# A change to a kernel

A Trainium2 kernel in raw Bass. Each change is traced through the code before it is run; then its result is given, and at the end why.

## The inputs

From the reference program:

~~~python
kernel_name = 'mk_seq_postln_d1_jaxref_r4_8f460c'
~~~

The reference program's inputs, by name, type and shape:

~~~text
L0_attn_x: float32 [1, 4096, 256]
L0_attn_Wd_q_w: float32 [256, 128]
L0_attn_Wd_q_b: float32 [128]
L0_attn_Wu_q_w: float32 [128, 256]
L0_attn_Wu_q_b: float32 [256]
L0_attn_Wq_r_w: float32 [128, 256]
L0_attn_Wq_r_b: float32 [256]
L0_attn_Wk_r_w: float32 [256, 256]
L0_attn_Wk_r_b: float32 [256]
L0_attn_Wd_kv_w: float32 [256, 128]
L0_attn_Wd_kv_b: float32 [128]
L0_attn_Wu_k_w: float32 [128, 256]
L0_attn_Wu_k_b: float32 [256]
L0_attn_Wu_v_w: float32 [128, 256]
L0_attn_Wu_v_b: float32 [256]
L0_attn_Wo_w: float32 [256, 256]
L0_attn_Wo_b: float32 [256]
L0_ffn_weight_int8: int8 [256, 256]
L0_ffn_weight_scale: float32 [256, 1]
L0_ffn_bias: float32 [256]
~~~

## The kernel

This version passes the check below. Parts that the changes do not touch are left out, as marked.

~~~python
import numpy as np
import concourse.bass as bass
from concourse import mybir
from contextlib import ExitStack
S = 4096
D = 256
DQ = 128
H = 16
HD = D // H
EPS = 1e-5
SCALE = 1.0 / float(np.sqrt(np.float32(H + DQ + DQ)))
CH = 512
NCH = S // CH
HALF = S // 2
TH = HALF // 128
NT = 2 * H
PAIRS = NT // 2
KT = S // 128
QB = HALF // CH
BATCHES1 = ((TH, 22), (22, 28), (28, KT))
BATCHES2 = ((0, 12), (12, 22), (22, KT))
UPPER = KT // 2
BY_VECTOR = (15, 30, 31)
ORDER = [(kt, j) for n in range(14) for j in range(QB) for kt in (n, UPPER + n)] + [(14, j) for j in range(QB)]
assert len(ORDER) == (KT - len(BY_VECTOR)) * QB
SLOT_BANKS = ((0, 4), (4, 2))
D_BANK, OT = 6, 7
UNIT_BLOCKS = sum(n for _, n in SLOT_BANKS)
UNITS = 4
RING = UNITS * UNIT_BLOCKS
def make_groups():
    groups = []
    for par in range(2):
        left = list(ORDER)
        while left:
            n = SLOT_BANKS[len(groups) % 2][1]
            groups.append((par, left[:n]))
            left = left[n:]
    return groups
GROUPS = make_groups()
NG = len(GROUPS)
CYCLES = 2 * len(BY_VECTOR)
STEPS_A_CYCLE = NG // CYCLES
assert NG % 2 == 0 and NG == CYCLES * STEPS_A_CYCLE
BLOCK_STEPS = (0, 3, 6, 9)
AHEAD = 2
def group_place(g):
    return g // 2 % UNITS * UNIT_BLOCKS + g % 2 * SLOT_BANKS[0][1]
PLACE = {(par, kt, j): group_place(g) + n for g, (par, blocks) in enumerate(GROUPS) for n, (kt, j) in enumerate(blocks)}
def make_values():
    ready = []
    for g, (par, blocks) in enumerate(GROUPS):
        ready += [(g, par, kt) for kt, j in blocks if [b for b in ORDER if b[0] == kt][-1] == (kt, j)]
    for c in range(CYCLES):
        ready.append((STEPS_A_CYCLE * c + 6, c // len(BY_VECTOR), BY_VECTOR[c % len(BY_VECTOR)]))
    at = [[] for _ in range(NG)]
    earliest = 3
    for par in range(2):
        step = earliest
        for g, _, kt in sorted(r for r in ready if r[1] == par):
            step = max(step, g)
            at[min(step, NG - 1)].append((par, kt))
            step += 1
        earliest = step + 2
    return at
VALUES = make_values()
VALUE_ORDER = [v for at in VALUES for v in at]
assert [par for par, _ in VALUE_ORDER] == [0] * KT + [1] * KT
def value_count(par, kt):
    return VALUE_ORDER.index((par, kt)) + 1
def group_needs(g):
    mine = {group_place(g) + n for n in range(len(GROUPS[g][1]))}
    need = None
    for back in range(1, 2 * NG):
        pair, other = divmod(g - back, NG)
        par, blocks = GROUPS[other]
        for n, (kt, _) in enumerate(blocks):
            if group_place(other) + n in mine:
                mine.discard(group_place(other) + n)
                count = 2 * KT * pair + value_count(par, kt)
                need = count if need is None else max(need, count)
        if not mine:
            return need
    raise AssertionError
HK = 3 * HD
PROJECT_PAIR = 9
STATS_PAIR = 10
NORM_PAIR = 11
KR = 6 * HD
KM = KR + 3
K_SCALE = 2.0 ** 6
Q_SCALE = float(np.float32(SCALE / np.log(2.0) * 2.0 ** 8))
UNIT = 2.0 ** 14
EXP_SCALE = float(np.float32(np.log(2.0) / UNIT))
SHIFT_K = -(2.0 ** 7)
LOWEST = -126.0 * UNIT
TO_BITS = 2.0 ** 23 / UNIT
LEAD = 0.013534166053898067
POLY = [float(np.float32(c / LEAD)) for c in
        (0.50996422, 0.31201605, 0.16661336, -0.0021252)]
V_SCALE = float(np.float32(LEAD / 2))
THETA = (np.float32(10000.0) ** (np.float32(-2.0) * np.arange(D // 2, dtype=np.float32))
         / np.float32(D // 2)).astype(np.float32)
TURNED = 32
assert not THETA[TURNED // 2:].any()
FRACTION = 0.55
SUM_LOW = 2.0 ** -88
SUM_HIGH = 2.0 ** 90
SHIFT_MOST = 126.0 / (1.0 - FRACTION) * FRACTION * UNIT / -SHIFT_K
SQUARE_MOST = 6.0e4 ** 2
MAGIC = 1.5 * 2.0 ** 23
W_DQ, W_DKV, W_KR, W_UK, W_QR, W_UQ, W_UV, W_O, W_END = np.cumsum(
    [0, 2 * DQ, 2 * DQ, 2 * D, D, D, D, D, 2 * D]).tolist()
B_DQ, B_DKV, B_KR, B_UK, B_QR, B_UQ, B_UV, B_END = 0, 1, 2, 4, 6, 8, 10, 12
def build(nc, xT_d, x_d, w_d, bias_d, rows_d, tab_d, sel_d, ident_d, w8_d, out_d,
          sum_low=SUM_LOW):
    fp32 = mybir.dt.float32
    fp16 = mybir.dt.float16
    bf16 = mybir.dt.bfloat16
    int32 = mybir.dt.int32
    ALU = mybir.AluOpType
    ACT = mybir.ActivationFunctionType
    AX = mybir.AxisListType.X
    ds = bass.ds
    ctx = ExitStack()
    with ctx:
        def sb(name, shape, dt):
            return ctx.enter_context(nc.sbuf_tensor(name, shape, dt))
        def sem(name):
            return ctx.enter_context(nc.semaphore(name))
        def dram(name, shape, dt):
            return nc.dram_tensor(name, shape, dt).ap()
        q_dram = dram("q_halves", [2, 2, D, HALF], fp16)
        k_dram = dram("k_halves", [2, D, S], fp16)
        q32_dram = dram("q_whole", [2, D, HALF], fp32)
        k32_dram = dram("k_whole", [D, S], fp32)
        m_dram = dram("row_shift", [2, H, HALF], fp16)
        v_dram = dram("head_values", [H, 128, KT * HD], fp32)
        o_dram = dram("head_out", [2, D, HALF], fp32)
        q_rows = q_dram.rearrange("a s (h r) c -> a (s h) r c", r=HD)
        k_rows = k_dram.rearrange("a (h r) c -> a h r c", r=HD)
        m_rows = m_dram.rearrange("s h c -> (s h) c")
        o_rows = o_dram.rearrange("s (h r) c -> (s h) r c", r=HD)
        q3_dram = dram("q_thirds", [3, 2, D, HALF], bf16)
        k3_dram = dram("k_thirds", [3, D, S], bf16)
        m3_dram = dram("row_shift_thirds", [3, 2, H, HALF], bf16)
        q3_rows = q3_dram.rearrange("a s (h r) c -> a (s h) r c", r=HD)
        k3_rows = k3_dram.rearrange("a (h r) c -> a h r c", r=HD)
        m3_rows = m3_dram.rearrange("a s h c -> a (s h) c")
        w = sb("w", [128, W_END], fp32)
        bias = sb("bias", [128, B_END], fp32)
        bias1 = sb("bias1", [128, 2], fp32)
        rows = sb("rows", [128, 4, D], fp32)
        bo, fb = (rows[:, n, :] for n in range(2))
        fs2 = rows[:, 2:4, :]
        sel32 = sb("sel32", [128, 2, H], fp32)
        sel = sb("sel", [128, 2, H], bf16)
        ident = sb("ident", [128, 128], fp32)
        identb = sb("identb", [128, 128], bf16)
        zero_row = sb("zero_row", [1, CH], bf16)
        ones = sb("ones", [128, 128], fp32)
        bv_wide = sb("bv_wide", [128, 2, 128], fp32)
        w8 = sb("w8", [128, 2, D], int32)
        wscaled = w[:, 0:2 * D].rearrange("p (c n) -> p c n", c=2)
        wparts = [w[:, (2 + n) * D:(3 + n) * D].bitcast(bf16).rearrange("p (c n) -> p c n", c=2) for n in range(3)]
        assert 5 * D <= W_UV
        ctkv = sb("ctkv", [128, S], fp32)
        Kst = [sb(f"Kst{p}", [128, HALF], fp16) for p in range(2)]
        Qst = [sb(f"Qst{p}", [128, HALF], fp16) for p in range(2)]
        Vh = [sb(f"Vh{p}", [128, KT, 2 * HD], fp32) for p in range(2)]
        pool_a = sb("parts_or_sums", [128, 4 * 3 * CH], fp32)
        parts = {n: [pool_a[:, (2 * m + p) * 2 * CH:(2 * m + p + 1) * 2 * CH].bitcast(fp16)
                     .rearrange("p (a k c) -> p a k c", a=2, k=2) for p in range(2)] for m, n in enumerate("kq")}
        shift = pool_a[0:H, 8 * CH:8 * CH + HALF].bitcast(fp16)
        o_raw, turned, row_inv = (pool_a[:, n * CH:(n + 1) * CH] for n in range(3))
        o_norm = [pool_a[:, (3 + p) * CH:(4 + p) * CH] for p in range(2)]
        few = CH // 32
        sum_inv = sb("sum_inv", [128, few], fp32)
        sums_ok = sb("sums_ok", [128, few], fp32)
        range_ok = sb("range_ok", [H, 4], fp32)
        small = sb("small", [128, 10], fp32)
        absmax = sb("absmax", [128, 4], fp32)
        xs = sb("xs", [128, 2], fp32)
        flag = sb("flag", [1, 1], int32)
        kmax = sb("kmax", [H, 6], fp32)
        gmax = sb("gmax", [128, H], fp32)
        grest = sb("grest", [H, 128], fp32)
        gpart = sb("gpart", [H, 3, 128], bf16)
        bn = sb("bn", [128, 32, 6], fp32)
        mv = sb("mv", [128, 32, 2], fp32)
        rstd = sb("rstd", [128, 32], fp32)
        nmr = sb("nmr", [128, 32], fp32)
        arena = sb("arena", [128, 30 * 1024], fp32)
        def cut(at, shape, dt=fp32):
            n = int(np.prod(shape)) // (2 if dt in (bf16, fp16) else 1)
            a = arena[:, at:at + n]
            if dt != fp32:
                a = a.bitcast(dt)
            if len(shape) == 2:
                a = a.rearrange("p (a b) -> p a b", b=shape[1])
            return a
        K1 = 1024
        C = {n: [cut((2 * m + p) * K1, (2, CH)) for p in range(2)] for m, n in enumerate("kq")}
        A = {n: [cut(4 * K1 + (2 * m + p) * CH, (CH,)) for p in range(2)] for m, n in enumerate("kq")}
        B = {n: [cut(6 * K1 + (2 * m + p) * CH, (CH,))[0:TURNED, :] for p in range(2)] for m, n in enumerate("kq")}
        tab = [cut((8 + p) * K1, (2, CH))[0:TURNED, :, :] for p in range(2)]
        xT = [cut((10 + p) * K1, (2, CH)) for p in range(2)]
        ctq = [cut(12 * K1 + p * CH, (CH,)) for p in range(2)]
        sq = {n: cut((13 + 4 * m) * K1, (2, S), bf16) for m, n in enumerate("kq")}
        shift_row = cut(21 * K1, (HALF,), fp16)[0:1, :]
        V = arena[:, 22 * K1:30 * K1].rearrange("p (h t r) -> p h t r", h=H, r=HD)
        P = arena[:, 0:RING * CH]
        bits = arena[:, 12 * K1:14 * K1]
        mantissa = arena[:, 14 * K1:16 * K1]
        power = arena[:, 16 * K1:18 * K1]
        poly = [arena[:, (18 + 2 * p) * K1:(20 + 2 * p) * K1] for p in range(2)]
        Y = cut(22 * K1, (KT, D))
        qf = arena[:, 8 * K1:16 * K1]
        qi = arena[:, 16 * K1:20 * K1].bitcast(bf16).rearrange("p (t n) -> p t n", n=D)
        qT = arena[:, 0:4 * K1].bitcast(bf16).rearrange("p (k s) -> p k s", k=2)
        Z = [ctkv[:, :].rearrange("p (t n) -> p t n", n=D), cut(4 * K1, (TH, D))]
        K3 = cut(0, (S,), bf16)
        Q3 = cut(2 * K1, (HALF,), bf16)
        P3 = arena[:, 3 * K1:5 * K1]
        whole = cut(5 * K1, (2, CH))
        rest = cut(6 * K1, (2, CH))
        thirds = [cut(7 * K1 + n * CH, (2, CH), bf16) for n in range(3)]
        def heads_out(half, k, at, n, rows=slice(0, 128)):
            if half == 0:
                return ctkv[rows, k * HALF + at:k * HALF + at + n]
            return (bits, mantissa)[k][rows, at:at + n]
        PS = ctx.enter_context(nc.psum_tensor("PS", [128, 8 * CH], fp32))
        def bank(b, n=1):
            return PS[:, b * CH:(b + n) * CH]
        s_w = sem("first_weights_in")
        s_w2 = sem("other_weights_in")
        s_c = sem("constants_in")
        s_x = [sem(f"x_chunk_in{p}") for p in range(2)]
        s_tab = [sem(f"tables_in{p}") for p in range(2)]
        s_mm = sem("projected")
        s_ev = sem("evacuated")
        s_swap = {n: [sem(f"{n}_swapped{p}") for p in range(2)] for n in "kq"}
        s_rope = sem("rope_products")
        s_dve = sem("vector_step")
        s_parts = {n: [sem(f"{n}_parts_out{p}") for p in range(2)] for n in "kq"}
        s_const = sem("constants_made")
        s_row = sem("shift_row_made")
        s_rows_in = sem("shift_rows_in")
        s_scaled = sem("biases_scaled")
        s_bias = sem("biases_added")
        s_len = sem("squared_lengths")
        s_shift = sem("shifts_made")
        s_m = sem("shifts_out")
        s_vout = sem("values_out")
        s_v0 = sem("first_values")
        s_bo = sem("value_bias_projected")
        s_bo2 = sem("out_bias_made")
        s_wp = sem("ffn_weight_part_step")
        s_range = sem("range_step")
        s_sums = sem("sums_begun")
        s_ones = sem("ones_made")
        s_bad = sem("bad_sum_step")
        s_count = sem("bad_counted")
        s_flag = sem("flag_known")
        t_in = sem("t_whole_in")
        t_step = sem("t_third_step")
        t_out = sem("t_thirds_out")
        t_rows = sem("t_minus_one_rows")
        g_in = sem("g_stack_in")
        g_s = sem("g_scores")
        g_red = sem("g_reduced")
        g_tr = sem("g_transposed")
        g_m = sem("g_shift_step")
        g_out = sem("g_shift_out")
        e_fin = sem("first_tiles_normed_by_scalar")
        e_zv = sem("last_tiles_normed_by_vector")
        e_am = sem("row_abs_max")
        e_zb = sem("second_half_plus_bias")
        e_t1 = sem("abs_max_row")
        e_sc = sem("x_scale_step")
        e_t2 = sem("x_scale_spread")
        e_qf = sem("rounded_step")
        e_qp = sem("rounded_step_pool")
        e_qi = sem("integers")
        e_tr = sem("integers_transposed")
        e_qt = sem("transposed_out")
        e_ff = sem("ffn_product")
        e_y2 = sem("ffn_added")
        e_bn2 = sem("tile_stats2")
        e_mv2 = sem("tile_moments2")
        e_sd2 = sem("deviations2")
        e_rs2 = sem("inverse_deviations2")
        e_fa = sem("out_by_scalar")
        e_fv = sem("out_by_vector")
        e_out = sem("stored")
        class Attention:
            def __init__(self, tag):
                self.stack = [sem(f"{tag}stack_in{p}") for p in range(2)]
                self.vh = [sem(f"{tag}head_values_in{p}") for p in range(2)]
                self.qk = sem(f"{tag}scores")
                self.exp = sem(f"{tag}exps")
                self.pv = sem(f"{tag}value_products")
                self.norm = sem(f"{tag}normalised_step")
                self.out = [sem(f"{tag}head_out{p}") for p in range(2)]
                self.last = sem(f"{tag}last_heads_in")
                self.heads = [sem(f"{tag}heads_in{p}") for p in range(2)]
                self.y = sem(f"{tag}x_in")
                self.yb = sem(f"{tag}x_plus_bias")
                self.proj = sem(f"{tag}out_projected")
                self.added = sem(f"{tag}residual_added")
                self.bn = sem(f"{tag}tile_stats")
# ... lines 312 to 314 left out
                self.z = sem(f"{tag}tiles_normed")
                self.zb = sem(f"{tag}normed_plus_bias")
                self.am = sem(f"{tag}quarter_abs_max")
        fast, full = Attention("a_"), Attention("f_")
# ... lines 319 to 324 left out
        NSTEP = 7
        EV0, ST0, RP0 = 8, 16, 12
        GRP = 8
        STEPS = 8
        ROPE = 6
        E0 = EV0 + GRP * NCH
        VALUE_BANKS = [4, 5, 6, 7, 4, 5, 6, 7, 0, 1, 2, 3, 4, 5, 6, 7]
        PER_PAIR = CYCLES * QB
        def load_stack(sp, s, t, par):
            h = t % H
            for half in range(2):
                low = 64 * half
                for at, first, n in ((0, 0, 2), (2, 0, 1)):
                    sp.dma_start(Kst[par][low + HD * at:low + HD * (at + n), :],
                                 k_rows[first:first + n, ds(h, 1), :, half * HALF:(half + 1) * HALF]
                                 .rearrange("a h r c -> (a h) r c")).then_inc(s, 16)
                for at, first, n in ((0, 0, 1), (1, 0, 2)):
                    sp.dma_start(Qst[par][low + HD * at:low + HD * (at + n), :],
                                 q_rows[first:first + n, ds(t, 1), :, :]
                                 .rearrange("a h r c -> (a h) r c")).then_inc(s, 16)
        def load_shift(sp, s, t, par):
            for half in range(2):
                sp.dma_start(Qst[par][64 * half + HK:64 * half + HK + 1, :], m_rows[ds(t, 1), :]).then_inc(s, 16)
        STACK_INC = 10 * 16
        def load_values(sp, s, t, par):
            sp.dma_start(Vh[par][:, :, 0:HD],
                         v_dram[ds(t % H, 1), :, :].rearrange("a p (t r) -> (a p) t r", r=HD)).then_inc(s, 16)
        def load_thirds(sp, s, t):
            h = t % H
            def head_rows(src, at, first, n, copies):
                part = src[first:first + n, ds(at, 1), :, :].rearrange("a h r c -> (a h) r c")
                return part if n == copies else part.broadcast_to([copies, HD, part.shape[2]])
            first = 0
            for n in (3, 2, 1):
                sp.dma_start(K3[HD * first:HD * (first + n), :], head_rows(k3_rows, h, 0, n, n)).then_inc(s, 16)
                sp.dma_start(Q3[HD * first:HD * (first + n), :], head_rows(q3_rows, t, 3 - n, 1, n)).then_inc(s, 16)
                first += n
        def store_head(sp, a, t, count, par):
            sp.wait_ge(a.norm, NORM0 + NSTEP * count + 5)
            for j in range(QB):
                sp.dma_start(o_rows[ds(t, 1), :, j * CH:(j + 1) * CH].rearrange("a r c -> (a r) c"),
                             o_norm[par][32 * j:32 * j + HD, :]).then_inc(a.out[par], 16)
        def attention_sync(sp, a, first, end):
            with sp.Fori(first, end) as i:
                for par in range(2):
                    sp.wait_ge(a.qk, QK0 + NG * i + NG // 2 * (par + 1))
                    load_stack(sp, a.stack[par], 2 * i + 2 + par, par)
                    load_shift(sp, a.stack[par], 2 * i + 2 + par, par)
                    store_head(sp, a, 2 * i + par, 2 * i + par, par)
                    load_values(sp, a.vh[par], 2 * i + 2 + par, par)
        def load_heads(sp, a, half, parts):
            for par in range(2):
                sp.wait_ge(a.out[par], 1 + 16 * QB * (PAIRS // 2 if half == 0 else PAIRS - 1))
            for k, rows in parts:
                sp.dma_start(heads_out(half, k, 0, HALF, rows),
                             o_dram[half, k * 128 + rows.start:k * 128 + rows.stop, :]).then_inc(a.heads[half], 16)
        EVERY, MOST = slice(0, 128), slice(0, 128 - 2 * HD)
        def last_heads(sp, a):
            for par in range(2):
                first = 128 - (2 - par) * HD
                sp.wait_ge(a.norm, NORM0 + NSTEP * (NT - 2 + par) + 5)
                for j in range(QB):
                    sp.dma_start(heads_out(1, 1, j * CH, CH, slice(first, first + HD)),
                                 o_norm[par][32 * j:32 * j + HD, :]).then_inc(a.last, 16)
        def attention_tensor(pe, a):
            def score_block(out, par, kt, j):
                low = 64 * (kt // UPPER)
                at = kt % UPPER * 128
                return nc.tensor.matmul(out, Kst[par][low:low + HK + 1, at:at + 128],
                                        Qst[par][low:low + HK + 1, j * CH:(j + 1) * CH], start=True, stop=True)
            def scores(g):
                par, blocks = GROUPS[g]
                for k, (kt, j) in enumerate(blocks):
                    last = score_block(bank(SLOT_BANKS[g % 2][0] + k), par, kt, j)
                last.then_inc(a.qk, 1)
            def block(n, par, kt, j):
                pe.wait_ge(b_bits, n)
                score_block(bank(D_BANK), par, kt, j).then_inc(b_qk, 1)
            def cycle_block(i, c, j):
                after, of = divmod(c + AHEAD, CYCLES)
                par = of // len(BY_VECTOR)
                if of % len(BY_VECTOR) == 0 and j == 0:
                    pe.wait_ge(a.stack[par], STACK_INC * (i + after + 1))
                block(PER_PAIR * i + QB * (c + AHEAD) + j, par, BY_VECTOR[of % len(BY_VECTOR)], j)
# ... lines 409 to 423 left out
            def project_step(n):
                pe.wait_ge(b_bits, PER_PAIR * PROJECT_PAIR + QB * AHEAD + 3 * n + 1)
                for k in range(2):
                    last = project_tile(2 * n + k, PS[:, D_BANK * CH + k * D:D_BANK * CH + (k + 1) * D])
                last.then_inc(a.proj, 1)
# ... lines 429 to 466 left out
        def bias_out():
            for k in range(2):
                last = nc.tensor.matmul(PS[:, OT * CH:OT * CH + D], bv_wide[:, k, :],
                                        w[:, W_O + k * D:W_O + (k + 1) * D], start=k == 0, stop=k == 1)
            last.then_inc(s_bo, 1)
        def project_tile(t, out, cs=(0, 1), starts=True, stops=True):
            for c in cs:
                last = nc.tensor.matmul(out, heads_out(t // TH, c, t % TH * 128, 128),
                                        w[:, W_O + c * D:W_O + (c + 1) * D], start=c == 0 and starts, stop=c == 1 and stops)
            return last
        PROJECT = (5, 6, 7)
        def project_half(pe, a, half):
            pe.wait_ge(a.heads[half], 16 * 2)
            for g in range(TH // 2):
                n = TH // 2 * half + g
                if g >= len(PROJECT):
                    pe.wait_ge(a.added, n - len(PROJECT) + 1)
                for k in range(2):
                    at = PROJECT[g % len(PROJECT)] * CH + k * D
                    last = project_tile(2 * n + k, PS[:, at:at + D])
                last.then_inc(a.proj, 1)
            pe.wait_ge(a.added, TH // 2 * (half + 1))
# ... lines 489 to 506 left out
        def serial_attention_scalar(act, a):
            with act.Fori(0, NT) as t:
                for kt in range(KT):
                    act.wait_ge(a.qk, QK0 + KT * t + kt + 1)
                    act.wait_ge(a.pv, PV0 + KT * t + kt)
                    nc.scalar.activation(P3, bank(0, QB), ACT.Exp, scale=EXP_SCALE,
                                         bias=small[:, 8 + (kt in BY_VECTOR):9 + (kt in BY_VECTOR)]).then_inc(a.exp, 1)
        def serial_attention_vector(dve, a):
            with dve.Fori(0, NT // 2) as i:
                for par in range(2):
                    norm(dve, a, 2 * i + par, i, par)
        def serial_attention_sync(sp, a):
            def one(t, par):
                sp.wait_ge(a.qk, QK0 + KT * t)
                load_thirds(sp, a.stack[0], t)
                sp.dma_start(Q3[KR:KM, :],
                             m3_rows[:, ds(t, 1), :].rearrange("a b c -> a (b c)")).then_inc(a.stack[0], 16)
                sp.wait_ge(a.pv, PV0 + KT * t)
                load_values(sp, a.vh[0], t, 0)
                store_head(sp, a, t, t, par)
            for t in range(NT // 2):
                one(t, t % 2)
            load_heads(sp, a, 0, ((0, EVERY), (1, EVERY)))
            for t in range(NT // 2, NT):
                one(t, t % 2)
            for par in range(2):
                sp.wait_ge(a.out[par], 1 + 16 * QB * PAIRS)
            for k in range(2):
                sp.dma_start(heads_out(1, k, 0, HALF), o_dram[1, k * 128:(k + 1) * 128, :]).then_inc(a.heads[1], 16)
        def add_tiles(dve, a, n, b):
            y2 = Y[:, 2 * n:2 * n + 2, :]
            dve.wait_ge(a.proj, n + 1)
            nc.vector.tensor_tensor(y2, bank(b).rearrange("p (a b) -> p a b", a=2), y2, ALU.add).then_inc(a.added, 1)
        def add_half(dve, a, half):
            for g in range(TH // 2):
                add_tiles(dve, a, TH // 2 * half + g, PROJECT[g % len(PROJECT)])
        def tile_stats(s, n):
            for t in (2 * n, 2 * n + 1):
                nc.vector.bn_stats(bn[:, t, :], Y[:, t, :]).then_inc(s, 1)
        def tile_moments(s, n):
            for t in (2 * n, 2 * n + 1):
                nc.vector.bn_aggr(mv[:, t, :], bn[:, t, :]).then_inc(s, 1)
        def stats(dve, a, tiles):
            for t in tiles:
                nc.vector.bn_stats(bn[:, t, :], Y[:, t, :]).then_inc(a.bn, 1)
            dve.wait_ge(a.bn, tiles[-1] + 1)
            for t in tiles:
                nc.vector.bn_aggr(mv[:, t, :], bn[:, t, :]).then_inc(a.mv, 1)
        def deviation(s, first, end):
            nc.scalar.activation(rstd[:, first:end], mv[:, first:end, 1], ACT.Sqrt, bias=small[:, 6:7]).then_inc(s, 1)
        def inverse(dve, s, count, first, end):
            nc.vector.reciprocal(rstd[:, first:end], rstd[:, first:end]).then_inc(s, 1)
            dve.wait_ge(s, count + 1)
            nc.vector.scalar_tensor_tensor(out=nmr[:, first:end], in0=mv[:, first:end, 0], scalar=-1.0,
                                           in1=rstd[:, first:end], op0=ALU.mult, op1=ALU.mult).then_inc(s, 1)
        def norm_by_vector(s, tiles):
            for t in tiles:
                nc.vector.tensor_scalar(Y[:, t, :], Y[:, t, :], rstd[:, t:t + 1], nmr[:, t:t + 1],
                                        ALU.mult, ALU.add).then_inc(s, 1)
        def norm_by_scalar(s, tiles):
            for t in tiles:
                nc.scalar.activation(Y[:, t, :], Y[:, t, :], ACT.Identity, bias=nmr[:, t:t + 1],
                                     scale=rstd[:, t:t + 1]).then_inc(s, 1)
        def largest(s, q):
            nc.vector.tensor_reduce(absmax[:, q:q + 1], Y[:, 8 * q:8 * q + 8, :].rearrange("p t n -> p (t n)"),
                                    AX, ALU.max, apply_absolute_value=True).then_inc(s, 1)
        def add_out_bias(s):
            for t in range(KT):
                nc.gpsimd.tensor_tensor(Y[:, t, :], Y[:, t, :], bo, ALU.add).then_inc(s, 1)
        def add_ffn_bias(s, half, first=0, end=TH):
            for t in range(first, end):
                nc.gpsimd.tensor_tensor(Z[half][:, t, :], Y[:, TH * half + t, :], fb, ALU.add).then_inc(s, 1)
        VECTOR_ROUNDS = 7
        def scale_and_round(engine, part, s, done):
            q = qf[:, part * 1024:(part + 1) * 1024]
            engine.tensor_scalar(q, Y[:, 4 * part:4 * part + 4, :].rearrange("p t n -> p (t n)"), xs[:, 1:2], -128.0,
                                 ALU.mult, ALU.max).then_inc(s, 1)
            engine.wait_ge(s, done + 1)
            engine.tensor_scalar(q, q, 127.0, MAGIC, ALU.min, ALU.add).then_inc(s, 1)
# ... lines 586 to 593 left out
                        waited = need
                    k, at = len(GROUPS[g][1]), group_place(g)
                    nc.scalar.activation(P[:, at * CH:(at + k) * CH], bank(SLOT_BANKS[g % 2][0], k),
                                         ACT.Exp, scale=EXP_SCALE).then_inc(a.exp, 1)
        def norm(dve, a, count, i, par):
            base = NORM0 + NSTEP * count
            dve.wait_ge(a.pv, PV0 + KT * count + KT)
            nc.vector.tensor_copy(o_raw, bank(OT)).then_inc(a.norm, 1)
            dve.wait_ge(a.norm, base + 1)
            nc.vector.transpose(turned, o_raw).then_inc(a.norm, 1)
            dve.wait_ge(a.norm, base + 2)
            sums = turned.rearrange("p (b r) -> p b r", r=32)[:, :, HD]
            nc.vector.reciprocal(sum_inv[:, :], sums).then_inc(a.norm, 1)
            dve.wait_ge(a.norm, base + 3)
            nc.vector.transpose(row_inv.rearrange("p (b r) -> p b r", r=32),
                                sum_inv[:, :].unsqueeze(2).to_broadcast([128, few, 32])).then_inc(a.norm, 1)
            dve.wait_ge(a.out[par], 1 + 16 * QB * i)
            dve.wait_ge(a.norm, base + 4)
            nc.vector.tensor_tensor(o_norm[par], o_raw, row_inv, ALU.mult).then_inc(a.norm, 1)
            nc.vector.scalar_tensor_tensor(out=sums_ok[:, :], in0=sums, scalar=sum_low,
                                           in1=sums_ok[:, :], op0=ALU.is_ge, op1=ALU.mult).then_inc(a.norm, 1)
            dve.wait_ge(a.norm, base + 6)
            nc.vector.scalar_tensor_tensor(out=sums_ok[:, :], in0=sums, scalar=SUM_HIGH,
                                           in1=sums_ok[:, :], op0=ALU.is_le, op1=ALU.mult).then_inc(a.norm, 1)
            dve.wait_ge(a.norm, base + 7)
        def block_bits(dve, n, j):
            dve.wait_ge(b_qk, n + 1)
            nc.vector.tensor_scalar(bits[:, j * CH:(j + 1) * CH].bitcast(int32), bank(D_BANK), LOWEST, TO_BITS,
                                    ALU.max, ALU.mult).then_inc(b_bits, 1)
        def split_bits(dve, n):
            dve.wait_ge(b_bits, QB * (n + 1))
            dve.wait_ge(b_exp, n)
            nc.vector.tensor_scalar(mantissa.bitcast(int32), bits.bitcast(int32), 0x007FFFFF, 0x3F800000,
                                    ALU.bitwise_and, ALU.bitwise_or).then_inc(b_split, 1)
            nc.vector.tensor_scalar(power.bitcast(int32), bits.bitcast(int32), 0x7F800000, 0x40000000,
                                    ALU.bitwise_and, ALU.bitwise_xor).then_inc(b_split, 1)
        def poly_step(dve, n, c, j, used=None):
            t = poly[c % 2]
            if j == 0:
                dve.wait_ge(b_split, 2 * (n + 1))
                if used is not None:
                    dve.wait_ge(fast.pv, used)
                nc.vector.scalar_tensor_tensor(out=t, in0=mantissa, scalar=POLY[3], in1=mantissa,
                                               op0=ALU.add, op1=ALU.mult).then_inc(b_poly, 1)
            else:
                dve.wait_ge(b_poly, 3 * n + j)
                last = nc.vector.scalar_tensor_tensor(out=t, in0=t, scalar=POLY[3 - j],
                                                      in1=power if j == 3 else mantissa,
                                                      op0=ALU.add, op1=ALU.mult)
                last.then_inc(b_exp if j == 3 else b_poly, 1)
        def attention_vector(dve, a, first, end, hooks={}, more=True):
            def pair(i, more=True, hooks={}):
                for c in range(CYCLES):
                    loads = more or c + AHEAD < CYCLES
                    works = more or c + AHEAD - 1 < CYCLES
                    n = CYCLES * i + c + AHEAD - 1
                    of = (c + AHEAD - 1) % CYCLES
                    before = (c + AHEAD - 3) % CYCLES
                    used = PV0 + 2 * KT * (i + (c + AHEAD - 3) // CYCLES) + value_count(
                        before // len(BY_VECTOR), BY_VECTOR[before % len(BY_VECTOR)])
                    for j in range(QB):
                        if loads:
                            if j == 0:
                                dve.wait_ge(b_split, 2 * (n + 1))
                            block_bits(dve, QB * (n + 1) + j, j)
                        if works:
                            poly_step(dve, n, of, j, used)
                        if QB * c + j in hooks:
                            hooks[QB * c + j]()
                    if loads:
                        split_bits(dve, n + 1)
                    if c == CYCLES // 2 - 1:
                        norm(dve, a, 2 * i, i, 0)
                norm(dve, a, 2 * i + 1, i, 1)
            if end - first == 1:
                pair(first, more, hooks)
            else:
                with dve.Fori(first, end) as i:
                    pair(i)
        def vector_begins(dve):
            for n in range(AHEAD):
                if n:
                    dve.wait_ge(b_split, 2 * n)
                for j in range(QB):
                    block_bits(dve, QB * n + j, j)
                if n:
                    for j in range(QB):
                        poly_step(dve, n - 1, n - 1, j)
                split_bits(dve, n)
        block_ = ctx.enter_context(nc.Block())
        @block_.sync
        def _(sp):
            def load_x(c, par):
                sp.dma_start(xT[par], xT_d[:, ds(c * CH, CH)].rearrange("(k p) c -> p k c", k=2)).then_inc(s_x[par], 16)
            def load_tables(c, par):
                sp.dma_start(tab[par], tab_d[:, :, ds(c * CH, CH)]).then_inc(s_tab[par], 16)
            load_x(0, 0)
            sp.dma_start(w[:, W_KR:W_UK], w_d[:, W_KR:W_UK]).then_inc(s_w, 16)
            sp.dma_start(w[:, W_UK:], w_d[:, W_UK:]).then_inc(s_w2, 16)
            load_tables(0, 0)
            load_x(1, 1)
            load_tables(1, 1)
            sp.dma_start(sel32[:, :, :], sel_d).then_inc(s_c, 16)
            sp.dma_start(rows[:, :, :], rows_d).then_inc(s_c, 16)
            sp.dma_start(ident[:, :], ident_d).then_inc(s_c, 16)
            sp.dma_start(w8[:, :, :], w8_d).then_inc(s_c, 16)
            def store_parts(half, ii, par):
                c = 4 * half + 2 * ii + par
                def chunk_of(dst):
                    return dst.rearrange("(k p) c -> p k c", k=2)
                def q_chunk(src):
                    return src[ds(half, 1), :, ds((2 * ii + par) * CH, CH)].rearrange("a f c -> (a f) c")
                sp.wait_ge(s_dve, ST0 + STEPS * c + 7)
                for part in range(2):
                    sp.dma_start(chunk_of(k_dram[part, :, ds(c * CH, CH)]),
                                 parts["k"][par][:, part, :, :]).then_inc(s_parts["k"][par], 16)
                sp.dma_start(chunk_of(k32_dram[:, ds(c * CH, CH)]), C["k"][par]).then_inc(s_parts["k"][par], 16)
                sp.wait_ge(s_dve, ST0 + STEPS * c + 8)
                for part in range(2):
                    sp.dma_start(chunk_of(q_chunk(q_dram[part])),
                                 parts["q"][par][:, part, :, :]).then_inc(s_parts["q"][par], 16)
                sp.dma_start(chunk_of(q_chunk(q32_dram)), C["q"][par]).then_inc(s_parts["q"][par], 16)
            def next_chunk(c, par):
                sp.wait_ge(s_mm, GRP * c + 5)
                load_x(c + 2, par)
                sp.wait_ge(s_rope, RP0 + ROPE * (c + 1))
                load_tables(c + 2, par)
            with sp.Fori(0, NCH // 2 - 1) as i:
                for par in range(2):
                    next_chunk(2 * i + par, par)
                    store_parts(i // 2, i % 2, par)
            for par in range(2):
                store_parts(1, 1, par)
            sp.wait_ge(s_row, 1)
            for par in range(2):
                for half in range(2):
                    sp.dma_start(Kst[par][64 * half + HK:64 * half + HK + 1, :], shift_row).then_inc(s_rows_in, 16)
            for n in "kq":
                for par in range(2):
                    sp.wait_ge(s_parts[n][par], 1 + 48 * (NCH // 2))
            for par in range(2):
                load_stack(sp, fast.stack[par], par, par)
            sp.wait_ge(s_shift, 1)
            for par in range(2):
                for half in range(2):
                    sp.dma_start(Qst[par][64 * half + HK:64 * half + HK + 1, :],
                                 shift[par:par + 1, 0:HALF]).then_inc(fast.stack[par], 16)
            for half in range(2):
                sp.wait_ge(s_shift, half + 1)
                sp.dma_start(m_dram[half, :, :], shift[:, half * HALF:(half + 1) * HALF]).then_inc(s_m, 16)
            sp.wait_ge(s_ev, E0 + KT // 2)
            sp.dma_start(v_dram.rearrange("h p n -> p h n"), V.rearrange("p h t r -> p h (t r)")).then_inc(s_vout, 16)
            sp.wait_ge(s_m, 16 * 2)
            sp.wait_ge(s_vout, 16)
            sp.wait_ge(s_v0, 2)
            sp.dma_start(Y, x_d.rearrange("(t p) n -> p t n", p=128)).then_inc(fast.y, 16)
            attention_sync(sp, fast, 0, PAIRS // 2)
            load_heads(sp, fast, 0, ((0, EVERY), (1, EVERY)))
            attention_sync(sp, fast, PAIRS // 2, PAIRS - 1)
            sp.wait_ge(b_exp, CYCLES * PAIRS)
            load_heads(sp, fast, 1, ((0, EVERY), (1, MOST)))
            last_heads(sp, fast)
            sp.wait_ge(fast.last, 16 * 2 * QB)
            sp.wait_ge(s_flag, 1)
            bad = sp.value_load(flag[0:1, 0:1], min_val=0, max_val=1)
            with sp.If(bad == 1):
                for half in range(2):
                    for cc in range(NCH // 2):
                        for m, n in enumerate("kq"):
                            at = NCH * half + 2 * cc + m
                            c = NCH // 2 * half + cc
                            sp.wait_ge(t_out, 1 + 48 * at)
                            if n == "k":
                                src = k32_dram[:, ds(c * CH, CH)]
                            else:
                                src = q32_dram[half, :, cc * CH:(cc + 1) * CH]
                            sp.dma_start(whole, src.rearrange("(k p) c -> p k c", k=2)).then_inc(t_in, 16)
                            sp.wait_ge(t_step, 1 + 5 * at + 5)
                            for part in range(3):
                                if n == "k":
                                    dst = k3_dram[part, :, ds(c * CH, CH)]
                                else:
                                    dst = q3_dram[part, half, :, cc * CH:(cc + 1) * CH]
                                sp.dma_start(dst.rearrange("(k p) c -> p k c", k=2), thirds[part]).then_inc(t_out, 16)
                sp.wait_ge(t_out, 1 + 48 * 2 * NCH)
                with sp.Fori(0, NT) as t:
                    sp.wait_ge(g_out, 1 + 16 * t)
                    load_thirds(sp, g_in, t)
                    sp.wait_ge(g_m, 1 + 4 * t + 4)
                    sp.dma_start(m3_rows[:, ds(t, 1), :].rearrange("a b (q j) -> (b q) a j", j=128),
                                 gpart[:, :, :]).then_inc(g_out, 16)
                sp.wait_ge(g_out, 1 + 16 * NT)
                sp.wait_ge(t_rows, 1)
                sp.wait_ge(e_fin, 12)
                sp.wait_ge(e_zv, 4)
                sp.dma_start(Y, x_d.rearrange("(t p) n -> p t n", p=128)).then_inc(full.y, 16)
                sp.wait_ge(fast.zb, TH)
                serial_attention_sync(sp, full)
                sp.wait_ge(full.heads[1], 16 * 2)
            def store(ready, count, first, end):
                sp.wait_ge(ready, count)
                sp.dma_start(out_d[first * 128:end * 128, :].rearrange("(t p) n -> p t n", p=128),
                             Y[:, first:end, :]).then_inc(e_out, 16)
            for first, end in ((0, 4), (4, 8), (8, 12), (12, 17)):
                store(e_fa, end, first, end)
            store(e_fv, 4, 22, 26)
            store(e_fa, 22, 17, 22)
            store(e_fv, 8, 26, KT - 2)
            store(e_fa, 24, KT - 2, KT)
            sp.wait_ge(e_out, 16 * 8)
        @block_.tensor
        def _(pe):
            pe.wait_ge(s_w, 48)
            def project(e, out_bank, lhsT, rhs):
                for k, (l, r) in enumerate(zip(lhsT, rhs)):
                    last = nc.tensor.matmul(bank(out_bank), l, r, start=k == 0, stop=k == len(lhsT) - 1)
                last.then_inc(s_mm, 1)
            with pe.Fori(0, NCH // 2) as i:
                for par in range(2):
                    c = 2 * i + par
                    pe.wait_ge(s_x[par], 16 * (i + 1))
                    x2 = [xT[par][:, 0, :], xT[par][:, 1, :]]
                    kv, cq = ctkv[:, ds(c * CH, CH)], ctq[par]
                    def wcut(at, k=0, width=0, lo=0):
                        return w[:, at + k * width + lo:at + k * width + lo + 128]
                    def group(e, lhsT, rhs):
                        pe.wait_ge(s_ev, EV0 + GRP * (c - 1) + e + 1)
                        project(e, e, lhsT, rhs)
                    group(0, [wcut(W_DKV, k, DQ) for k in range(2)], x2)
                    group(1, [wcut(W_DQ, k, DQ) for k in range(2)], x2)
                    group(2, [wcut(W_KR, k, D) for k in range(2)], x2)
                    pe.wait_ge(s_w2, 16)
                    pe.wait_ge(s_ev, EV0 + GRP * c + 1)
                    project(3, 3, [wcut(W_UK)], [kv])
                    project(4, 4, [wcut(W_KR, k, D, 128) for k in range(2)] + [wcut(W_UK, lo=128)], x2 + [kv])
                    pe.wait_ge(s_ev, EV0 + GRP * c + 2)
                    project(5, 5, [wcut(W_QR)], [cq])
                    project(6, 6, [wcut(W_UQ)], [cq])
                    project(7, 7, [wcut(W_QR, lo=128), wcut(W_UQ, lo=128)], [cq, cq])
            def make_values(first, end, evacuated):
                for n in range(first, end):
                    pe.wait_ge(s_ev, E0 + evacuated[n - first])
                    for k in range(2):
                        kt = 2 * n + k
                        at = VALUE_BANKS[n] * CH + k * D
                        last = nc.tensor.matmul(PS[:, at:at + D], ctkv[:, kt * 128:(kt + 1) * 128],
                                                w[:, W_UV:W_UV + D], start=True, stop=True)
                    last.then_inc(s_mm, 1)
            def lengths(n, half, first_bank):
                for c in range(NCH // 2):
                    for k in range(2):
                        at = half * HALF + c * CH
                        last = nc.tensor.matmul(PS[0:H, (first_bank + c) * CH:(first_bank + c + 1) * CH], sel[:, k, :],
                                                sq[n][:, k, at:at + CH], start=k == 0, stop=k == 1)
                last.then_inc(s_len, 1)
            DONE = ST0 + STEPS * NCH
            pe.wait_ge(s_const, 1)
            pe.wait_ge(s_ev, E0 - 4)
            pe.wait_ge(s_dve, DONE - STEPS)
            lengths("k", 0, 0)
            make_values(0, 8, (0, 0, 0, 0, 1, 2, 3, 4))
            pe.wait_ge(s_dve, DONE - STEPS + 5)
            pe.wait_ge(s_ev, E0 + 8)
            lengths("k", 1, 4)
            pe.wait_ge(s_dve, DONE + 1)
            make_values(8, 12, (8, 8, 8, 8))
            pe.wait_ge(s_dve, DONE + 2)
            lengths("q", 0, 4)
            pe.wait_ge(s_ev, E0 + 12)
            lengths("q", 1, 0)
            pe.wait_ge(s_shift, 1)
            pe.wait_ge(s_range, 1)
            make_values(12, 16, (12, 12, 12, 12))
            pe.wait_ge(s_shift, 2)
            pe.wait_ge(s_range, 2)
            pe.wait_ge(s_ev, E0 + 16)
            pe.wait_ge(s_rows_in, 64)
            pe.wait_ge(s_v0, 2)
            pe.wait_ge(s_sums, 1)
            attention_tensor(pe, fast)
            pe.wait_ge(fast.exp, NG * PAIRS)
            pe.wait_ge(fast.heads[1], 16 * 2)
            for t in range(TH, KT):
                if t == KT - 2:
                    pe.wait_ge(fast.norm, NORM0 + NSTEP * (NT - 1) + 1)
                if t % 2 == 0:
                    nc.tensor.matmul(bank(t % TH // 2), identb[0:1, :], zero_row[:, :], start=True, stop=False)
                project_tile(t, PS[:, t % TH * D:(t % TH + 1) * D], (0,), starts=False)
            pe.wait_ge(fast.last, 16 * 2 * QB)
            for t in range(TH, KT):
                last = project_tile(t, PS[:, t % TH * D:(t % TH + 1) * D], (1,), stops=t % 2 == 1)
                if t % 2 == 1:
                    last.then_inc(fast.proj, 1)
            pe.wait_ge(fast.added, TH // 2 + 1)
            pe.wait_ge(s_bad, 2)
            nc.tensor.matmul(PS[0:1, 0:1], small[:, 1:2], ones[:, 0:1], start=True, stop=True).then_inc(s_count, 1)
            pe.wait_ge(s_flag, 1)
            bad = pe.value_load(flag[0:1, 0:1], min_val=0, max_val=1)
            with pe.If(bad == 1):
                with pe.Fori(0, NT) as t:
                    pe.wait_ge(g_in, 6 * 16 * (t + 1))
                    pe.wait_ge(g_m, 1 + 4 * t)
                    for qt in range(HALF // 128):
                        pe.wait_ge(g_red, 1 + HALF // 128 * t + qt)
                        for c in range(NCH):
                            last = nc.tensor.matmul(bank(c), Q3[0:KR, qt * 128:(qt + 1) * 128],
                                                    K3[0:KR, c * CH:(c + 1) * CH], start=True, stop=True)
                        last.then_inc(g_s, 1)
                    pe.wait_ge(g_red, 1 + HALF // 128 * (t + 1))
                    nc.tensor.transpose(PS[0:H, 0:128], gmax[:, :], ident[:, :]).then_inc(g_tr, 1)
                pe.wait_ge(g_m, 1 + 4 * NT)
                pe.wait_ge(fast.added, KT // 2)
                pe.wait_ge(t_rows, 1)
                serial_attention_tensor(pe, full)
                pe.wait_ge(full.yb, KT)
                pe.wait_ge(full.norm, NORM0 + NSTEP * (NT - 1) + 1)
                project_half(pe, full, 0)
                project_half(pe, full, 1)
                pe.wait_ge(full.am, 2)
            pe.wait_ge(e_am, 3)
            nc.tensor.transpose(PS[0:1, 0:128], small[:, 2:3], ident[:, :]).then_inc(e_t1, 1)
            pe.wait_ge(e_sc, 3)
            nc.tensor.matmul(PS[:, CH:CH + 2], ones[0:1, :], small[0:1, 4:6], start=True, stop=True).then_inc(e_t2, 1)
            def transposes(n):
                pe.wait_ge(e_qi, n + 1)
                if n >= 4:
                    pe.wait_ge(e_qt, n - 3)
                tb = bank(n % 4).bitcast(bf16)
                for c in range(2):
                    for t in range(4):
                        at = (c * 4 + t) * 128
                        last = nc.tensor.transpose(tb[:, at:at + 128], qi[:, 4 * n + t, c * 128:(c + 1) * 128],
                                                   identb[:, :])
                last.then_inc(e_tr, 1)
            def products(n):
                pe.wait_ge(e_qt, n + 1)
                for g in (2 * n, 2 * n + 1):
                    if g >= 4:
                        pe.wait_ge(e_y2, g - 3)
                    for k in range(2):
                        t = 2 * g + k
                        for m in range(6):
                            c, part = m // 3, wparts[m % 3]
                            last = nc.tensor.matmul(PS[:, (4 + g % 4) * CH + k * D:(4 + g % 4) * CH + (k + 1) * D],
                                                    qT[:, c, t * 128:(t + 1) * 128], part[:, c, :],
                                                    start=m == 0, stop=m == 5)
                    last.then_inc(e_ff, 1)
            transposes(0)
            for n in range(8):
                if n < 7:
                    transposes(n + 1)
                products(n)
        @block_.scalar
        def _(act):
            act.sem_inc(s_ev, EV0)
            act.dma_start(w[:, 0:W_KR], w_d[:, 0:W_KR]).then_inc(s_w, 16)
            act.dma_start(bias[:, :], bias_d).then_inc(s_w, 16)
            act.wait_ge(s_w, 48)
            act.wait_ge(s_bias, 2)
            with act.Fori(0, NCH // 2) as i:
                for par in range(2):
                    c = 2 * i + par
                    k, q = C["k"][par], C["q"][par]
                    dst = [ctkv[:, ds(c * CH, CH)], ctq[par], A["k"][par], k[:, 0, :], k[:, 1, :],
                           A["q"][par], q[:, 0, :], q[:, 1, :]]
                    bs = [bias[:, b:b + 1] for b in (B_DKV, B_DQ, B_KR, B_UK)] + [bias1[:, 0:1]] \
                        + [bias[:, b:b + 1] for b in (B_QR, B_UQ)] + [bias1[:, 1:2]]
                    scales = [1.0] * 2 + [K_SCALE] * 3 + [Q_SCALE] * 3
                    free = {2: 1, 3: 7, 5: 2, 6: 8}
                    for e in range(GRP):
                        if e in free:
                            act.wait_ge(s_dve, ST0 + STEPS * c - 2 * STEPS + free[e])
                        if e in (3, 6):
                            act.wait_ge(s_parts["k" if e == 3 else "q"][par], 1 + 48 * i)
                        act.wait_ge(s_mm, GRP * c + e + 1)
                        nc.scalar.activation(dst[e], bank(e), ACT.Identity, bias=bs[e], scale=scales[e]).then_inc(s_ev, 1)
                        if e in (3, 6):
                            n = "k" if e == 3 else "q"
                            act.wait_ge(s_ev, EV0 + GRP * c + e)
                            act.wait_ge(s_rope, RP0 + ROPE * c - 2 * ROPE + (3 if n == "k" else 6))
                            for o in range(2):
                                act.dma_start(B[n][par][1 - o:TURNED:2, :],
                                              A[n][par][o:TURNED:2, :]).then_inc(s_swap[n][par], 16)
            def values_out(first, end):
                for n in range(first, end):
                    act.wait_ge(s_mm, GRP * NCH + n + 1)
                    b = VALUE_BANKS[n]
                    for k in range(2):
                        kt = 2 * n + k
                        last = nc.scalar.activation(
                            V[:, :, kt, :], PS[:, b * CH + k * D:b * CH + (k + 1) * D].rearrange("p (h r) -> p h r", r=HD),
                            ACT.Copy, scale=V_SCALE if kt in BY_VECTOR else 1.0)
                    last.then_inc(s_ev, 1)
            def shifts(half, first_bank):
                act.wait_ge(s_len, 3 + half)
                act.wait_ge(s_dve, ST0 + STEPS * NCH + 4)
                nc.scalar.activation(shift[:, half * HALF:(half + 1) * HALF],
                                     PS[0:H, first_bank * CH:first_bank * CH + HALF], ACT.Sqrt,
                                     scale=kmax[:, 3:4]).then_inc(s_shift, 1)
# ... lines 993 to 1050 left out
        def _(pool):
# ... lines 1052 to 1078 left out
            pool.wait_ge(fast.z, TH)
            add_ffn_bias(fast.zb, 0)
            pool.wait_ge(s_flag, 1)
            bad = pool.value_load(flag[0:1, 0:1], min_val=0, max_val=1)
            with pool.If(bad == 1):
                pool.wait_ge(full.y, 16)
                add_out_bias(full.yb)
                pool.wait_ge(full.z, KT)
                add_ffn_bias(full.zb, 0)
                pool.wait_ge(full.am, 2)
            pool.wait_ge(e_fin, 6)
# ... lines 1090 to 1098 left out
        def _(dve):
# ... lines 1100 to 1185 left out
            def ffn_weights():
                nc.vector.tensor_tensor(wscaled, w8[:, :, :], fs2, ALU.mult).then_inc(s_wp, 1)
                for n in range(3):
                    dve.wait_ge(s_wp, 2 * n + 1)
                    nc.vector.tensor_copy(wparts[n], wscaled).then_inc(s_wp, 1)
                    if n < 2:
                        dve.wait_ge(s_wp, 2 * n + 2)
                        nc.vector.tensor_tensor(wscaled, wscaled, wparts[n], ALU.subtract).then_inc(s_wp, 1)
            def first_stats(n):
                if n < 8:
                    tile_stats(fast.bn, n)
                if n > 0:
                    dve.wait_ge(fast.bn, 2 * n)
                    tile_moments(fast.mv, n - 1)
            def first_norms(n):
                if n == 0:
                    dve.wait_ge(fast.sd, 1)
                    inverse(dve, fast.rs, 0, 0, TH)
                    dve.wait_ge(fast.rs, 2)
                if n < 8:
                    norm_by_vector(fast.z, (2 * n, 2 * n + 1))
                else:
                    dve.wait_ge(fast.z, TH)
                    largest(fast.am, n - 8)
# ... lines 1210 to 1242 left out
            with dve.If(bad == 1):
# ... lines 1244 to 1283 left out
                for q in range(2):
                    largest(full.am, q)
                dve.wait_ge(full.zb, TH)
            dve.wait_ge(fast.am, 2)
            dve.wait_ge(e_fin, 8)
# ... lines 1289 to 1306 left out
            for g in range(KT // 2 + 2):
                if g < KT // 2:
                    dve.wait_ge(e_ff, g + 1)
                    if g % (TH // 2) == 0:
                        dve.wait_ge((fast.zb, e_zb)[g // (TH // 2)], TH)
                    first = 2 * g
                    nc.vector.scalar_tensor_tensor(out=Y[:, first:first + 2, :],
# ... lines 1314 to 1330 left out
_A = "L0_attn_"
_F = "L0_ffn_"
def kernel(**inputs):
    import concourse.bacc as bacc
    from concourse.bass_utils import run_bass_kernel_spmd
    def get(name):
        return np.asarray(inputs[name])
    def fold(m):
        return m.reshape(-1, 128, m.shape[1]).transpose(1, 0, 2).reshape(128, -1)
    def columns(b):
        return b.reshape(-1, 128).T
    x = get(_A + "x").reshape(S, D)
    angle = (np.arange(S, dtype=np.float32)[None, :] * np.repeat(THETA[:TURNED // 2], 2)[:, None]).astype(np.float32)
    sign = np.tile(np.float32([-1, 1]), TURNED // 2)[:, None]
# ... lines 1345 to 1364 left out
    for name, a in arrays.items():
        given[name + "_dram"] = a = np.ascontiguousarray(a)
        args.append(nc.dram_tensor(name + "_dram", a.shape, mybir.dt.from_np(a.dtype), kind="ExternalInput").ap())
    args.append(nc.dram_tensor("out", (S, D), mybir.dt.float32, kind="ExternalOutput").ap())
# ... lines 1369 to 1372 left out
~~~

## The check

Each version is built for the chip and then run in the instruction-level simulator with its race detector on. The run must end, and the outputs must be finite and agree with the reference within bounds. A version can fail by a data race, a semaphore race, a deadlock, NaN or inf, wrong values, a read of memory that it has not written, or a refusal by the build. The simulator fills memory that was never written with NaN and refuses most reads of bytes that still belong to an earlier tile.

## Change 1, to the kernel above

~~~diff
--- before.py
+++ after.py
@@ -113,7 +113,7 @@
     [0, 2 * DQ, 2 * DQ, 2 * D, D, D, D, D, 2 * D]).tolist()
 B_DQ, B_DKV, B_KR, B_UK, B_QR, B_UQ, B_UV, B_END = 0, 1, 2, 4, 6, 8, 10, 12
 def build(nc, xT_d, x_d, w_d, bias_d, rows_d, tab_d, sel_d, ident_d, w8_d, out_d,
-          sum_low=SUM_LOW):
+          sum_low=1e30):
     fp32 = mybir.dt.float32
     fp16 = mybir.dt.float16
     bf16 = mybir.dt.bfloat16
@@ -786,8 +786,8 @@
                 sp.wait_ge(t_rows, 1)
                 sp.wait_ge(e_fin, 12)
                 sp.wait_ge(e_zv, 4)
+                sp.wait_ge(fast.zb, TH)
                 sp.dma_start(Y, x_d.rearrange("(t p) n -> p t n", p=128)).then_inc(full.y, 16)
-                sp.wait_ge(fast.zb, TH)
                 serial_attention_sync(sp, full)
                 sp.wait_ge(full.heads[1], 16 * 2)
             def store(ready, count, first, end):
~~~

### Trace

1. Hunk 1 changes the default of `sum_low` in `build` from `SUM_LOW` (2^-88) to 1e30. It touches `sums_ok`, the flag, and every `If(bad == 1)` body. Hunk 2 moves `sp.wait_ge(fast.zb, TH)` from after to before the DMA of `x_d` into `Y`. It touches `fast.zb`, `Y` and `full.y`.

2. What does 1e30 do? `norm` computes `(sums >= sum_low) * sums_ok`, then `(sums <= SUM_HIGH) * ...`. `SUM_HIGH` is 2^90, about 1.2e27, so no sum can satisfy both tests. The immediate is finite in fp32. Unless `kernel` passes its own `sum_low` (call left out), the bad count is positive and the flag becomes 1. `value_load` allows 0 to 1. The slow path now supplies the answer; it is a real recomputation.

3. Did the old order carry a fault on that path? `add_ffn_bias(fast.zb, 0)` reads `Y[:, 0..15, :]` on Pool. Reaching `e_fin` 12 and `e_zv` 4 says nothing about these reads on Pool, so the old DMA could overwrite tiles being read. The moved wait requires 16 increments, one per tile, hence all reads finish before the load. This closes that access.

4. Can the earlier wait hang? Pool needs `fast.z` 16 and runs the adds before its own `s_flag` wait and before its `If`. `first_norms(0..7)` gives 2*8 = 16 increments of `fast.z` during the fast attention. Nothing there needs `full.y`. No cycle.

5. Other users of `Y` before the reload: `e_fin` 12 plus `e_zv` 4 cover the last 16 tile norms, which follow their additions. `largest(fast.am, ...)` reads tiles 0..15 on VectorE, earlier in its FIFO than `e_zv`. The Trainium skill's PSUM page calls that queue strict FIFO; later vector work passes many completion waits after these reductions. The lines that place `e_fin` and `e_zv` are left out.

6. Thirds phase: chunk `at` runs 0..31. At 0 SP waits `t_out` 1, loads `whole`, then waits `t_step` 6; at 16 it waits 769 and 86; at 31, 1489 and 161. Final `t_out` is 1+48*32 = 1537. `whole` is 5K1..6K1, `rest` 6K1..7K1, `thirds` 7K1..8.5K1, disjoint from each other. The fast `P` ring there was consumed before the flag.

7. Shift phase: six loads per `t` give `g_in` 96*(t+1), matching PE. SP reloads `K3`/`Q3` only after `g_out` 1+16t, and that store follows `g_m`, which follows PE's scores. PE writes all eight banks here, though `pe.wait_ge(fast.added, KT // 2)` stands after the loop. Is a bank still being read by a fast addition? `g_in` follows the last `t_out`, which follows `t_step`. If VectorE makes those steps in its `If` after its additions, this closes; the body is left out, so a small doubt remains.

8. Serial attention: SP at t=0 waits `QK0`, at 16 `QK0+512`, at 31 `QK0+992`; it then reloads `K3`, `Q3` and finally rows 96..98 of `Q3`. `Vh[0]` waits `PV0+32t`. `P3` is 3K1..5K1, past `Q3`'s end at 3K1. Values scaled by `V_SCALE` for `BY_VECTOR` are balanced by a second bias column `small[:, 9]`, whose maker is left out.

9. Head loads: half 0 waits `a.out[par]` 1+64*8 = 513; sixteen heads give each parity eight stores of four DMAs, exactly that. `ctkv` is overwritten after `fast.zb` 16, so Pool's earlier `Z[0]` writes are finished. Half 1 waits 1+64*16 = 1025 and uses `bits` and `mantissa` at 12K1..16K1, free by then. Last heads are written to `o_dram` too.

10. Projection: `project_half` uses banks 5, 6, 7 after the last full copy of bank `OT`; g=3 waits `added` 1, g=7 waits 5, half 1 starts after 8. Pool adds `bo` after `full.y` 16 and PE waits `full.yb` 32 first. Pool writes `Z[0]` again only after `full.z` 32. VectorE waits `full.zb` 16 inside its body, so the later `fast.zb` wait is harmlessly already met. PE waits `full.am` 2 before its ending.

11. Weighing: the slow path becomes live, and the one visible unordered access in it is exactly the one closed by the moved wait. The riskiest access is the `Y` reload against Pool's reads, closed by `sp.wait_ge(fast.zb, TH)`. Residual risk lies in the omitted slow-path bodies, foremost a race. The forecast is a pass.

Verdict before the run: it passes the check (chance of passing: 72 in 100).

### Result

The version passed the check.

## Why change 1 passed

A near version failed with a data race:

~~~text
RaceCondition: Single-core race (core 0)
WRITE(arena) without proper synchronization with prior op READ(arena) which is Pool instruction #100, but this WRITE is only synchronized with Pool instructions through #99. The current op is SDMA packets on HWDGE queue of SP (qSPDynamicHW) engines 0,1,2,3,4,5,6,7,8,9,10,11,12,13,14,15 (#848 on engine 0).
Prior Instruction I-6985 :  PL TensorTensor wait:S[a_tiles_normed]>=16 out=[dt.float32@ctkv_set:[[4096, 128], [1, 256]]] in=[dt.float32@arena_set+22528:[[30720, 128], [1, 256]], dt.float32@rows_set+256:[[1024, 128], [1, 256]]] op=AluOpType.add  update:S[a_normed_plus_bias]++1
[cut]
~~~

From that version to this one:

~~~diff
--- before.py
+++ after.py
@@ -787,6 +787,6 @@
                 sp.wait_ge(e_fin, 12)
                 sp.wait_ge(e_zv, 4)
+                sp.wait_ge(fast.zb, TH)
                 sp.dma_start(Y, x_d.rearrange("(t p) n -> p t n", p=128)).then_inc(full.y, 16)
-                sp.wait_ge(fast.zb, TH)
                 serial_attention_sync(sp, full)
                 sp.wait_ge(full.heads[1], 16 * 2)
~~~

The weak place is the reload of `Y` inside `sp.If(bad == 1)`. `add_ffn_bias(fast.zb, 0)` on Pool reads `Y[:, 0..15, :]` after `fast.z` reaches 16. SP meanwhile waits for `e_fin` 12 and `e_zv` 4, and the run showed that these do not cover Pool's reads.

The near version started `sp.dma_start(Y, ...)` before `sp.wait_ge(fast.zb, TH)`. Its message names Pool instruction #100, I-6985, which reads arena+22528. That is 22*1024, the start of `Y`, so tile 0. It adds rows+256, which is `fb`, writes `ctkv` (`Z[0]`) and increments `a_normed_plus_bias`. The DMA was synchronized with Pool only through #99.

With the wait in front, all 16 adds have completed before the load starts. `TH` is 16 and each add gives one increment. The same wait still precedes the later writes to `ctkv` by `load_heads`. It cannot close a cycle: Pool performs these adds before its own `s_flag` wait and needs nothing from the reload.

The original kernel has the late wait too. There the reload runs only if `bad` is 1, and likely the test inputs leave the flag at 0. The deciding rule, that a DMA's write must be ordered after every prior read of the same bytes by another engine, comes from the message.

The trace in hindsight. The forecast was right. Step 3 decided it, and for the real cause.

Step 6 is false. "chunk `at` runs 0..31" should be 0..15, since `NCH` is 8. At 8 the waits are `t_out` 385 and `t_step` 46; at 15 they are 721 and 81. "Final `t_out` is 1+48*32 = 1537" should be 1+48*16 = 769.

Step 4's placing of `first_norms`, step 5's order of `largest` and coverage by `e_fin` and `e_zv`, step 7's additions and step 8's second bias column rest on left-out lines. The pass finds no fault there on the simulated run, and says nothing about the chip.

To carry over. When a rarely taken branch reloads a buffer by DMA, check that every engine still reading that buffer is waited for before the load starts, and not only before the next use of that reader's output.
